# A change to a kernel

A Trainium2 kernel in raw Bass. Each change is traced through the code before it is run; then its result is given, and at the end why.

## The inputs

From the reference program:

~~~python
kernel_name = 'mk_conv_seq_d1_conv_nhwc768_1b4fcf'
_drawn_inputs = setup_inputs
def setup_inputs(seed: int = 0):
    np.random.seed(seed)
    _w = jnp.asarray
    def _rec_inputs():
        import jax
        import jax.numpy as jnp
        _gk = jax.random.key(seed)
        x = -4.65e-05 + 0.9999 * jax.random.normal(jax.random.fold_in(_gk, 1), (4, 128, 128, 768), jnp.float32)
        return x
    x = _rec_inputs()
    def _L0_conv_setup():
        import jax, jax.numpy as jnp
        import numpy as np
        HIDDEN = 768
        NUM_BLOCKS = 8
        BLOCK = HIDDEN // NUM_BLOCKS
        FACTOR = 1
        LAMBDA = 0.01
        SCALE = 0.02
        def _softshrink(v, lam):
            return jnp.sign(v) * jnp.maximum(jnp.abs(v) - lam, 0.0)
        key = jax.random.key(seed)
        k0, k1, k2, k3, k4 = jax.random.split(key, 5)
        B, H, W, C = (4, 128, 128, HIDDEN)
        x = jax.random.normal(k0, (B, H, W, C), dtype=jnp.float32)
        w1 = SCALE * jax.random.normal(k1, (2, NUM_BLOCKS, BLOCK, BLOCK * FACTOR), dtype=jnp.float32)
        b1 = SCALE * jax.random.normal(k2, (2, NUM_BLOCKS, BLOCK * FACTOR), dtype=jnp.float32)
        w2 = SCALE * jax.random.normal(k3, (2, NUM_BLOCKS, BLOCK * FACTOR, BLOCK), dtype=jnp.float32)
        b2 = SCALE * jax.random.normal(k4, (2, NUM_BLOCKS, BLOCK), dtype=jnp.float32)
        return {'x': x, 'w1': w1, 'b1': b1, 'w2': w2, 'b2': b2}
    _L0_conv_all = _L0_conv_setup()
    _L0_conv_in = {k: v for k, v in _L0_conv_all.items() if k in ('w1', 'b1', 'w2', 'b2', )}
    del _L0_conv_all
    return {
        "x": x,
        "L0_conv_w1": _L0_conv_in["w1"],
        "L0_conv_b1": _L0_conv_in["b1"],
        "L0_conv_w2": _L0_conv_in["w2"],
        "L0_conv_b2": _L0_conv_in["b2"],
    }
def setup_inputs(seed=0):
    import zlib
    import numpy as np
    out = dict(_drawn_inputs(seed))
    spreads = {}
    factors = {'L0_conv_b1': 8.0}
    for name, (base, spread) in spreads.items():
        noise = np.random.default_rng([zlib.crc32(name.encode()), seed]).standard_normal(out[name].shape)
        drawn = base * np.exp(spread * noise) if base else spread * noise
        out[name] = jnp.asarray(drawn.astype(out[name].dtype))
    for name, factor in factors.items():
        out[name] = (out[name] * factor).astype(out[name].dtype)
    return out
~~~

## The kernel

This version passes the check below. Parts that the changes do not touch are left out, as marked.

~~~python
from contextlib import ExitStack
import numpy as np
import concourse.bass as bass
from concourse import mybir
F32 = mybir.dt.float32
F32R = mybir.dt.float32r
ALU = mybir.AluOpType
ACT = mybir.ActivationFunctionType
IMAGES, SIZE, HIDDEN, BLOCKS = 4, 128, 768, 8
BLOCK = HIDDEN // BLOCKS
UNITS = IMAGES * BLOCKS
HALF = SIZE // 2
LAMBDA = 0.01
FW_EVEN, FW_ODD, FH, IH, IH_FIRST, FLIP_RE, FLIP_IM, IW_COS, IW_SIN = (slice(SIZE * i, SIZE * (i + 1)) for i in range(9))
GROUPS = [(1, 2, 3, 4), (0, None, HALF, None)] + [tuple(range(k, k + 4)) for k in range(5, HALF - 3, 4)]
GROUPS += [(HALF - 3, HALF - 2, HALF - 1, None)]
NS = len(GROUPS)
REAL = 1
PITCH = SIZE + 4
TILE_ROWS = 3 * SIZE // 4
MIDDLE = TILE_ROWS // 2
THIRD = BLOCK // 3
SPREAD = SIZE // 4
A_ROWS = 4
NA = TILE_ROWS // A_ROWS
CHUNK = 4
NQ = BLOCK // CHUNK
RING = 4
BATCH = 2
F_SLOTS = [(0, HALF + 1), (HALF + 1, SIZE)]
PIECES = [(1, 11), (12, 23), (24, 35), (36, 47)]
NP = len(PIECES)
FOLD_ROWS = 6
NFOLD = 2 * NP
A_ORDER = [g for t in range(NP) for b in range(3) for g in ((t, b), (2 * NP - 1 - t, b))]
def group_rows(t, b):
    if t < NP:
        return [12 * t + 3 * i + b for i in range(A_ROWS)]
    return [j if j < TILE_ROWS else MIDDLE for j in (12 * t + 3 * i + 3 - b for i in range(A_ROWS))]
# ... lines 40 to 58 left out
    last = spread[SPREAD // 2:]
    if b == 0:
        last = last[-1:] + last[:-1]
    return spread[:SPREAD // 2] + own + last
EARLY = 18
INNER = (48, 81)
SEGMENTS = [(0, 0, BLOCK, 0, 0), (0, BLOCK, SIZE, 1, 0), (1, 0, HALF, 1, SIZE - BLOCK), (1, HALF, SIZE, 0, 0),
            (2, 0, BLOCK - HALF, 0, HALF), (2, BLOCK - HALF, SIZE, 1, 0)]
W2_COLUMNS = [tile * 2 * BLOCK for tile, *_ in SEGMENTS]
NEGATED = [(BLOCK, SIZE, 0), (0, HALF, 2 * BLOCK), (BLOCK - HALF, HALF, 4 * BLOCK), (HALF, SIZE, 4 * BLOCK)]
# ... lines 69 to 91 left out
    parts = [even * scale, odd * scale, fh[slot_rows()], ih[:, sum_rows(1)], ih[:, sum_rows(0)], (np.eye(SIZE) + flip) / 2, (np.eye(SIZE) - flip) / 2,
             iw_cos * scale, iw_sin * scale]
    return np.concatenate(parts, axis=1).astype(np.float32)
def fourier_mlp(nc, x, w1, b1, w2, b2, dft, out):
    with ExitStack() as ctx:
        def sb(name, shape, dtype=F32):
            return ctx.enter_context(nc.sbuf_tensor(name, shape, dtype))
        def sem(name):
            return ctx.enter_context(nc.semaphore(name))
        xs = [sb(f"x{i}", [SIZE, TILE_ROWS, SIZE]) for i in range(2)]
        spectrum = sb("spectrum", [SIZE, SIZE * PITCH])
        U = spectrum[:, :].rearrange("p (s j) -> p s j", j=PITCH)
        whole = [sb(f"whole{i}", [SIZE, 2, SIZE, 2]) for i in range(2)]
# ... lines 105 to 110 left out
        sums_high, sums_low = (sb(f"sums_{x}", [SIZE, RING, SIZE, CHUNK], F32R) for x in ("high", "low"))
# ... lines 112 to 120 left out
        LOW_ROW = 32
# ... lines 122 to 126 left out
        psum = ctx.enter_context(nc.psum_tensor("psum", [SIZE, 8, 512], F32))
        def bank(i, p=SIZE, n=512):
            return psum[0:p, i, 0:n]
        E_BANKS, F_BANKS = 3, [0, 1, 7]
        AHEAD = 2
        def bank_a(at):
            return bank(2 + at if at < AHEAD else 4 + at % 4)
        def banks_b(s):
            return 6 if s == 1 else 0
        def bank_b(s, k):
# ... lines 137 to 144 left out
        def rows_d(s):
            return 8 if None not in GROUPS[s] else 6
        def parts_d(s):
            return bank_d(s).rearrange("p q c -> p c q")[:, :, 0:rows_d(s)]
        bank_flip = bank(0, SIZE, 2 * BLOCK).rearrange("p (k c) -> p k c", k=2)
        def bank_e(q):
            return bank(4 + q % E_BANKS).rearrange("p (c h) -> p h c", h=SIZE)
        def bank_f(q):
            return bank(F_BANKS[q % len(F_BANKS)] if q < NQ - 1 else 0).rearrange("p (h c) -> p h c", c=CHUNK)
        def spread_sums(q):
            first = bank_f(q)[:, 0]
            return bass.AP(first.tensor, first.offset, [first.ap[0], [(SIZE - SPREAD // 2) * CHUNK, 2], [CHUNK, SPREAD // 2], [1, CHUNK]])
        def spread_part(t, q):
            b, c = divmod(q * CHUNK, THIRD)
            second = (MIDDLE, MIDDLE + 2, MIDDLE + 1)[b]
            first = t[:, b, BLOCK + c:BLOCK + c + CHUNK]
            return bass.AP(first.tensor, first.offset, [first.ap[0], [(second - b) * SIZE, 2], [3 * SIZE, SPREAD // 2], [1, CHUNK]])
        x_loaded = [[sem(f"x_loaded{i}_{p}") for p in range(NP)] for i in range(2)]
        half_set, x_halved = sem("half_set"), sem("x_halved")
# ... lines 164 to 166 left out
        W_LOADS = 7 + 3 * len(SEGMENTS) + 3
        W_SIGNS = 2 + len(NEGATED)
# ... lines 169 to 173 left out
        u_zeroed = sem("u_zeroed")
        early_gathered, first_halved = sem("early_gathered"), sem("first_halved")
        whole_gathered, halved_gathered = sem("whole_gathered"), sem("halved_gathered")
        a_done, evens_copied, odds_copied = sem("a_done"), sem("evens_copied"), sem("odds_copied")
        b_done, b_copied = sem("b_done"), sem("b_copied")
        c_done, relu_done = sem("c_done"), sem("relu_done")
        d_done, excess_done, shrunk = sem("d_done"), sem("excess_done"), sem("shrunk")
        b2_split, seeded = sem("b2_split"), sem("seeded")
        flip_done, flip_copied = sem("flip_done"), sem("flip_copied")
        e_done, high_copied, low_copied = sem("e_done"), sem("high_copied"), sem("low_copied")
        f_done, f_added = sem("f_done"), sem("f_added")
        pool_steps, dve_sums = sem("pool_steps"), sem("dve_sums")
        unfold_even, unfolded = sem("unfold_even"), sem("unfolded")
        block = ctx.enter_context(nc.Block())
        PAIRS = UNITS // 2
        UNROLL = 2
        PER_IMAGE = BLOCKS // 2
# ... lines 191 to 194 left out
        def mirrored(t, lo, hi):
            return t[:, TILE_ROWS - hi:TILE_ROWS - lo + 1, :][:, ::-1, :]
# ... lines 197 to 213 left out
        TRANSFERS = [14] + [12] * (NP - 1)
        def columns(s):
            return [k for k, kw in enumerate(GROUPS[s]) if kw is not None]
        def first_parts(lo, hi):
            j = 2 + 2 * GROUPS[0][0]
            return U[:, lo:hi, j:j + 8].rearrange("p s (y c r) -> p c y s r", y=2, c=2)
        def pairs(s):
            return 1 if GROUPS[s][1] is None else 2
        def evict_views(g):
            (t, b), (own, spread) = g, group_slots(*g)
            j = 2 if t < NP else 4
            third = U[b * THIRD:(b + 1) * THIRD, spread:spread + A_ROWS, j:j + SIZE]
            if g == (2 * NP - 1, 0):
                return U[0:BLOCK, own:own + A_ROWS - 1, j:j + SIZE], U[0:BLOCK, HALF:HALF + 1, 2:SIZE + 2], third
            return U[0:BLOCK, own:own + A_ROWS, j:j + SIZE], third
        @block.sync
        def _(sp):
            def load_piece(m, par, p):
                for tile, image in transfers(xs[par], pixels(x, m, par), p):
                    sp.dma_start(tile, image).then_inc(x_loaded[par][p], 16)
            def load_w(m, par):
                blk = (m % PER_IMAGE) * 2 + par
                def put(dst, src):
                    sp.dma_start(dst, src).then_inc(w_loaded[par], 16)
                put(w1_whole[par][0:BLOCK], w1[:, blk].rearrange("r i o -> i r o"))
                for t, lo, rows in ((w1_whole, BLOCK, slice(HALF, BLOCK)), (w1_halved, 0, slice(0, HALF)),
                                    (w1_halved, HALF, slice(0, HALF))):
                    for half in range(2):
                        put(t[par][lo:lo + rows.stop - rows.start, half], w1[half ^ 1, blk, rows])
                for (tile, lo, hi, r, c), col in zip(SEGMENTS, W2_COLUMNS):
                    rows = slice(c, c + hi - lo)
                    for half in range(2):
                        put(w2t[par][lo:hi, col + half * BLOCK:col + (half + 1) * BLOCK], w2[half ^ r, blk, rows])
                    with nc.allow_non_contiguous_dma(reason="a bias on each partition"):
                        put(b1t[par][lo:hi, tile:tile + 1], b1[r, blk, rows].unsqueeze(1))
                put(b2_rows[par][:, :, :], b2[:, blk].partition_broadcast(SIZE))
                for row in (0, LOW_ROW):
                    put(b2t[par][row:row + 1, :].rearrange("p (r c) -> p r c", r=2), b2[:, blk].unsqueeze(0))
            def store_piece(m, par, p):
                sp.wait_ge(unfolded, (m * 2 + par) * NP + (p + 1))
                for tile, image in transfers(xs[par], pixels(out, m, par), p):
                    sp.dma_start(image, tile).then_inc(x_stored[par][p], 16)
            sp.dma_start(mats[:, :], dft[:, 0:7 * SIZE]).then_inc(mats_loaded, 16)
            sp.dma_start(excess[:, :, :].rearrange("p a b -> p (a b)")[:, 0:2 * SIZE],
                         dft[:, 7 * SIZE:]).then_inc(iw_loaded, 16)
            for p in range(NP):
                load_piece(0, 0, p)
            load_w(0, 0)
            for p in range(NP):
                load_piece(0, 1, p)
            load_w(0, 1)
            with sp.Fori(0, PAIRS - 1) as m:
                for par in range(2):
                    for p in range(NP + 1):
                        if p < NP:
                            store_piece(m, par, p)
                        if p > 0:
                            sp.wait_ge(x_stored[par][p - 1], (m + 1) * (16 * TRANSFERS[p - 1]))
                            load_piece(m + 1, par, p - 1)
                        if p == 0:
                            load_w(m + 1, par)
            for par in range(2):
                for p in range(NP):
                    store_piece(PAIRS - 1, par, p)
            for par in range(2):
                for p in range(NP):
                    sp.wait_ge(x_stored[par][p], PAIRS * (16 * TRANSFERS[p]))
        @block.gpsimd
        def _(pool):
            def fold(m, par):
                t = xs[par]
                steps = (m * 2 + par - 1) * (2 * NFOLD)
                for i in range(NFOLD):
                    lo, hi = max(i * FOLD_ROWS, 1), i * FOLD_ROWS + (FOLD_ROWS - 1)
                    if i % 2 == 0:
                        pool.wait_ge(x_loaded[par][i // 2], (m + 1) * (16 * TRANSFERS[i // 2]))
                    up, down, twice = t[:, lo:hi + 1, :], mirrored(t, lo, hi), doubled[:, 0:hi + 1 - lo]
                    if i > 0:
                        pool.wait_ge(x_folded[par], m * NFOLD + i)
                    else:
                        ends, odd, twice_odd = t[:, 0:MIDDLE + 1:MIDDLE, 0:BLOCK], t[:, MIDDLE, BLOCK:], doubled[:, FOLD_ROWS - 1, BLOCK:]
                        pool.tensor_tensor(ends, ends, ends, ALU.add)
                        pool.tensor_tensor(twice_odd, odd, odd, ALU.add)
                        pool.tensor_tensor(t[:, 0, BLOCK:], t[:, 0, BLOCK:], odd, ALU.add)
                    pool.tensor_tensor(twice, down, down, ALU.add).then_inc(pool_steps, 1)
                    pool.tensor_tensor(up, up, down, ALU.add).then_inc(pool_steps, 1)
                    pool.wait_ge(pool_steps, steps + 2 * (i + 1))
                    if i == 0:
                        pool.tensor_tensor(odd, t[:, 0, BLOCK:], twice_odd, ALU.subtract)
                    pool.tensor_tensor(down, up, twice, ALU.subtract).then_inc(x_folded[par], 1)
            def halve(n, par):
                part = xs[par][:, :, BLOCK:]
                pool.wait_ge(a_done, n * NA + NA)
                pool.tensor_tensor(part, part, half[:, :].unsqueeze(2).broadcast_to([SIZE, TILE_ROWS, THIRD]),
                                   ALU.mult).then_inc(x_halved, 1)
            pool.memset(half[:, :], 0.5).then_inc(half_set, 1)
            pool.wait_ge(half_set, 1)
            halve(0, 0)
            fold(0, 1)
            with pool.Fori(1, PAIRS) as m:
                for par in range(2):
                    pool.wait_ge(x_folded[1 - par], (m + par) * NFOLD)
                    halve(m * 2 + par - 1, 1 - par)
                    fold(m, par)
            halve(UNITS - 1, 1)
        @block.scalar
        def _(act):
            def gather_whole(s):
                w, j = whole[s % 2], 2 + 2 * GROUPS[s][0]
                if s == REAL:
                    re, im = (U[:, :, j:j + 2].rearrange("p s k -> p k s") for j in (2, SIZE + 2))
                    act.activation(w[0:BLOCK, :, :, 0], re[0:BLOCK], ACT.Copy)
                    act.activation(w[BLOCK:SIZE, :, :, 0], im[HALF:BLOCK], ACT.Copy).then_inc(whole_gathered, 1)
                elif s == 0:
                    parts = first_parts(*INNER)
                    act.activation(w[0:BLOCK, :, slice(*INNER)], parts[0:BLOCK, 0], ACT.Copy)
                    act.activation(w[BLOCK:SIZE, :, slice(*INNER)], parts[HALF:BLOCK, 1], ACT.Copy).then_inc(whole_gathered, 1)
                elif GROUPS[s][3] is None:
                    act.activation(w[0:BLOCK, 0], U[0:BLOCK, :, j:j + 2], ACT.Copy)
                    act.activation(w[BLOCK:SIZE, 0], U[HALF:BLOCK, :, j + 2:j + 4], ACT.Copy)
                    act.activation(w[0:BLOCK, 1, :, 0], U[0:BLOCK, :, j + 4], ACT.Copy)
                    act.activation(w[BLOCK:SIZE, 1, :, 0], U[HALF:BLOCK, :, j + 5], ACT.Copy).then_inc(whole_gathered, 1)
                else:
                    parts = U[:, :, j:j + 8].rearrange("p s (y c r) -> p c y s r", y=2, c=2)
# ... lines 338 to 363 left out
                    act.wait_ge(shrunk, n * NS + s)
                act.activation(excess[:, :, 0:rows_d(s)], parts_d(s), ACT.Relu, bias=over[:, 0:1]).then_inc(excess_done, 1)
            def forward(n):
                for at in range(0, NA, 2):
                    act.wait_ge(a_done, n * NA + (at + 1))
                    src = bank_a(at).rearrange("p (s j) -> p s j", s=A_ROWS)
                    rows, third = evict_views(A_ORDER[at])
                    act.activation(rows, src[0:BLOCK], ACT.Copy)
                    act.activation(third, src[BLOCK:], ACT.Copy).then_inc(evens_copied, 1)
            def negate(m, par, k):
                act.wait_ge(w_loaded[par], (m + 1) * W_LOADS * 16)
                parts = [w1_whole[par][BLOCK:SIZE, 0], w1_halved[par][:, 0]]
                parts += [w2t[par][lo:hi, col:col + BLOCK] for lo, hi, col in NEGATED]
                for part in parts[2 * k:2 * k + 2]:
                    act.activation(part, part, ACT.Copy, scale=-1.0).then_inc(w_negated, 1)
            def layers(m, par, n, last):
                act.wait_ge(u_zeroed, n + 2)
                act.wait_ge(evens_copied, n * (NA // 2) + NA // 2)
                act.wait_ge(odds_copied, n * (NA // 2) + NA // 2)
                gather_whole(0)
                act.wait_ge(w_loaded[par], (m + 1) * W_LOADS * 16)
                gather_halved(1)
                gather_whole(1)
                for k in range(NS // 2 + 2):
                    odd, even = 2 * k + 1, 2 * k + 2
                    if k > 0 and odd < NS:
                        act.wait_ge(b_done, n * NS + (odd - 1))
                        gather_whole(odd)
                    if k > 0:
                        hide(par, n, even - 4)
                    if k > 1:
                        exceed(n, odd - 4)
                    if k > 0 and odd - 2 < NS:
                        hide(par, n, odd - 2)
                    if k > 0 and odd < NS:
                        gather_halved(odd)
                    if 0 <= k - NS // 4 < W_SIGNS // 2 and not last:
                        negate(m + par, 1 - par, k - NS // 4)
                    if even < NS:
                        act.wait_ge(b_done, n * NS + (even - 1))
                        gather_whole(even)
                    if k > 0:
                        exceed(n, even - 4)
                    if even < NS:
                        gather_halved(even)
                act.wait_ge(flip_done, n + 1)
                act.activation(U[:, 0:BLOCK, SIZE + 2:].rearrange("p c k -> p k c"), bank_flip,
                               ACT.Copy).then_inc(flip_copied, 1)
            def inverse(n):
                for q in range(NQ):
                    act.wait_ge(e_done, n * NQ + (q + 1))
                    act.activation(sums_high[:, q % RING], bank_e(q), ACT.Copy).then_inc(high_copied, 1)
            def turn(loop, last=False):
                for unit in range(2 * UNROLL):
                    m, par = loop * UNROLL + unit // 2, unit % 2
                    n = m * 2 + par
                    forward(n)
                    layers(m, par, n, last and unit == 2 * UNROLL - 1)
                    inverse(n)
            for k in range(W_SIGNS // 2):
                negate(0, 0, k)
            with act.Fori(0, PAIRS // UNROLL - 1) as loop:
                turn(loop)
            turn(PAIRS // UNROLL - 1, last=True)
        @block.vector
        def _(dve):
            dve.memset(over[:, :], -LAMBDA).then_inc(padding_set, 1)
# ... lines 431 to 441 left out
            for i, (lo, hi) in enumerate(PIECES):
# ... lines 443 to 450 left out
                if i == 0:
                    dve.scalar_tensor_tensor(odd, odd, -2.0, t[:, 0, BLOCK:], op0=ALU.mult, op1=ALU.add)
                dve.scalar_tensor_tensor(down, down, -2.0, up, op0=ALU.mult, op1=ALU.add).then_inc(x_folded[0], 2)
            dve.memset(U[0:BLOCK, HALF + 1:SIZE, 2:4], 0.0).then_inc(u_zeroed, 1)
            def unfold_step(n, par, k):
                x_unit, (lo, hi) = xs[par], PIECES[k // 2]
                up, down = x_unit[:, lo:hi + 1, :], mirrored(x_unit, lo, hi)
                if k == 0:
                    dve.wait_ge(f_added, n * NQ + NQ)
                even, odd = x_unit[:, 0, BLOCK:], x_unit[:, MIDDLE, BLOCK:]
                if k % 2 == 0:
                    if k == 0:
                        dve.tensor_tensor(even, even, odd, ALU.add)
                    dve.tensor_tensor(up, up, down, ALU.add).then_inc(unfold_even, 1)
                else:
                    dve.wait_ge(unfold_even, n * NP + (k // 2 + 1))
# ... lines 467 to 469 left out
            def split_bias(m, par, k):
                n = m * 2 + par
                if k == 0:
                    dve.wait_ge(w_loaded[par], (m + 1) * W_LOADS * 16)
                    dve.tensor_copy(b2_parts[0:1, :], b2t[par][0:1, :]).then_inc(b2_split, 1)
                elif k == 1:
                    dve.tensor_copy(b2_high[LOW_ROW:, :], b2t[par][LOW_ROW:, :]).then_inc(b2_split, 1)
                else:
                    dve.wait_ge(b2_split, n * 3 + 2)
                    dve.tensor_tensor(b2_parts[LOW_ROW:LOW_ROW + 1, :], b2t[par][LOW_ROW:, :], b2_high[LOW_ROW:, :],
                                      ALU.subtract).then_inc(b2_split, 1)
            def forward(n):
                dve.memset(U[0:BLOCK, 0:HALF + 1, SIZE + 2:SIZE + 4], 0.0).then_inc(u_zeroed, 1)
                for at in range(1, NA, 2):
                    dve.wait_ge(a_done, n * NA + (at + 1))
                    src = bank_a(at).rearrange("p (s j) -> p s j", s=A_ROWS)
                    views = evict_views(A_ORDER[at])
                    if len(views) == 3:
                        dve.tensor_copy(views[0], src[0:BLOCK, 0:A_ROWS - 1])
                        dve.tensor_copy(views[1], src[0:BLOCK, A_ROWS - 1:])
                    else:
                        dve.tensor_copy(views[0], src[0:BLOCK])
                    dve.tensor_copy(views[-1], src[BLOCK:]).then_inc(odds_copied, 1)
                    if at in (EARLY - 1, EARLY + 1):
                        dve.wait_ge(evens_copied, n * (NA // 2) + EARLY // 2)
                        dve.wait_ge(odds_copied, n * (NA // 2) + EARLY // 2)
                        lo, hi = (0, INNER[0]) if at < EARLY else (INNER[1], SIZE)
                        parts = first_parts(lo, hi)
                        dve.tensor_copy(whole[0][0:BLOCK, :, lo:hi], parts[0:BLOCK, 0])
                        dve.tensor_copy(whole[0][BLOCK:SIZE, :, lo:hi], parts[HALF:BLOCK, 1]).then_inc(early_gathered, 1)
                        for y in range(2):
                            dve.tensor_copy(halved[0][y * HALF:(y + 1) * HALF, lo:hi], parts[0:HALF, 1, y])
                dve.wait_ge(evens_copied, n * (NA // 2) + NA // 2)
                dve.wait_ge(odds_copied, n * (NA // 2) + NA // 2)
                parts = first_parts(*INNER)
                dve.tensor_copy(halved[0][0:HALF, slice(*INNER)], parts[0:HALF, 1, 0])
                dve.tensor_copy(halved[0][HALF:SIZE, slice(*INNER)], parts[0:HALF, 1, 1]).then_inc(first_halved, 1)
            def mix(n, s):
                dve.wait_ge(b_done, n * NS + (s + 1))
                dve.tensor_copy(mixed[s % 2][:, 0:pairs(s)], both_b(s)[:, 0:pairs(s)]).then_inc(b_copied, 1)
# ... lines 510 to 519 left out
            def seed(par, n, s):
                k = rows_d(s) // 2
                dve.wait_ge(shrunk, n * NS + (s - 1))
                dve.tensor_copy(bank_d(s).rearrange("p (k r) c -> p k r c", r=2)[:, 0:k],
                                b2_rows[par][:, :, :].unsqueeze(1).broadcast_to([SIZE, k, 2, BLOCK])).then_inc(seeded, 1)
            def layers(m, par, n, first, last):
                mix(n, 0)
                for k in range(1, NS // 2 + 2):
                    odd, even = 2 * k - 1, 2 * k
                    if odd < NS:
                        mix(n, odd)
                    hide_middle(par, n, even - 2)
                    if k <= 2 * NP and not first:
                        unfold_step(n - 1, 1 - par, k - 1)
                    if k > 1:
                        shrink(n, odd - 2)
                    if odd < NS:
                        hide_middle(par, n, odd)
                    if 1 < k and odd < NS:
                        seed(par, n, odd)
                    if even < NS:
                        mix(n, even)
                    shrink(n, even - 2)
                    if even < NS:
                        seed(par, n, even)
                    if 0 <= k - NS // 4 < 3 and not last:
                        split_bias(m + par, 1 - par, k - NS // 4)
            def inverse(par, n):
                x_unit = xs[par]
                for batch in range(0, NQ + BATCH, BATCH):
                    for q in range(batch, batch + BATCH):
                        if q < NQ:
                            dve.wait_ge(high_copied, n * NQ + (q + 1))
                            dve.tensor_tensor(sums_low[:, q % RING], bank_e(q), sums_high[:, q % RING],
                                              ALU.subtract).then_inc(low_copied, 1)
                    for q in range(batch - BATCH, batch):
                        if q >= 0:
                            dve.wait_ge(f_done, n * NQ + (q + 1))
                            part = x_unit[:, :, q * CHUNK:(q + 1) * CHUNK]
                            dve.scalar_tensor_tensor(part, part, 0.5, bank_f(q)[:, SPREAD // 2:SIZE - SPREAD // 2], op0=ALU.mult, op1=ALU.add)
                            part = spread_part(x_unit, q)
                            if q == 0:
                                dve.wait_ge(x_halved, n + 1)
                            dve.tensor_tensor(part, part, spread_sums(q), ALU.add).then_inc(f_added, 1)
            def turn(loop, first=False, last=False):
                for unit in range(2 * UNROLL):
                    m, par = loop * UNROLL + unit // 2, unit % 2
                    n = m * 2 + par
                    forward(n)
                    layers(m, par, n, first and unit == 0, last and unit == 2 * UNROLL - 1)
                    inverse(par, n)
            for k in range(3):
                split_bias(0, 0, k)
            turn(0, first=True)
            with dve.Fori(1, PAIRS // UNROLL - 1) as loop:
                turn(loop)
            turn(PAIRS // UNROLL - 1, last=True)
            for k in range(2 * NP):
                unfold_step(UNITS - 1, 1, k)
        @block.tensor
        def _(pe):
            def mat(columns):
                return mats[:, columns]
            def stage_a(m, par, n, first, end):
                for at, g in list(enumerate(A_ORDER))[first:end]:
                    if at % (NA // NP) == 0:
                        pe.wait_ge(x_folded[par], m * NFOLD + 2 * (at // (NA // NP) + 1))
                    if at >= AHEAD + 4:
                        pe.wait_ge(odds_copied if at % 2 else evens_copied, n * (NA // 2) + (at // 2 - 1))
                    if at == 3:
                        pe.wait_ge(f_added, n * NQ)
                    for i, j in enumerate(group_rows(*g)):
                        last = pe.matmul(bank_a(at)[:, i * SIZE:(i + 1) * SIZE], xs[par][:, j, :],
                                         mat(FW_EVEN if g[0] < NP else FW_ODD), start=True, stop=True)
                        if j == MIDDLE:
                            last = pe.matmul(bank_a(at)[0:BLOCK, i * SIZE:(i + 1) * SIZE], xs[par][:, j, 0:BLOCK],
                                             mat(FW_EVEN), start=True, stop=True)
                    last.then_inc(a_done, 1)
            def wait_banks_b(n, s):
                if s == 0:
                    pe.wait_ge(f_added, n * NQ)
                elif s >= 2:
                    pe.wait_ge(b_copied, n * NS + (s if s > 2 else 1))
            def stage_b_whole(par, n, s):
                if s == 0:
                    pe.wait_ge(w_negated, (n + 1) * W_SIGNS)
                    pe.wait_ge(early_gathered, n * 2 + 2)
                if s % 2 == 0:
                    wait_banks_b(n, s)
                pe.wait_ge(whole_gathered, n * NS + (s + 1))
                for k in columns(s):
                    last = pe.matmul(bank_b(s, k), whole[s % 2][:, k // 2, :, k % 2], w1_whole[par][:, :, :].rearrange("p r o -> p (r o)"),
# ... lines 612 to 614 left out
            def stage_b_halved(par, n, s):
# ... lines 616 to 628 left out
                if s % 2 == 0:
                    last.then_inc(b_done, 1)
            def stage_c(n, s):
                pe.wait_ge(b_copied, n * NS + (s + 1))
                if s >= 1:
                    pe.wait_ge(relu_done, n * (2 * NS) + 2 * s)
                    pe.wait_ge(middle_done, n * NS + s)
                for i in range(pairs(s)):
                    flat = mixed[s % 2][:, i].rearrange("p y o -> p (y o)")
                    out = [bank_c[:, 0, i], middle_c[:, i], bank_c[:, 1, i]]
                    for tile in range(3 if i + 2 in columns(s) else 2):
                        last = pe.matmul(out[tile], flat[:, tile * SIZE:(tile + 1) * SIZE], mat(FH), start=True, stop=True)
                last.then_inc(c_done, 1)
# ... lines 642 to 678 left out
            def stage_e(n, q):
                if q == 0:
                    pe.wait_ge(shrunk, n * NS + NS)
                    pe.wait_ge(flip_copied, n + 1)
                if q >= E_BANKS:
                    pe.wait_ge(low_copied, n * NQ + (q - E_BANKS + 1))
                for i in range(CHUNK):
                    last = pe.matmul(bank_e(q)[:, :, i], U[:, q * CHUNK + i, 4:], mat(IH_FIRST if q * CHUNK < THIRD else IH), start=True, stop=True)
                last.then_inc(e_done, 1)
            def stage_f(n, q):
                pe.wait_ge(low_copied, n * NQ + (q + 1))
                if q == NQ - 1:
                    pe.wait_ge(f_added, n * NQ + (NQ - 2))
                elif q >= len(F_BANKS):
                    pe.wait_ge(f_added, n * NQ + (q - len(F_BANKS) + 1))
                for j, (lo, hi) in enumerate(F_SLOTS):
                    high, low, out = sums_high[:, q % RING, lo:hi], sums_low[:, q % RING, lo:hi], bank_f(q)[:, lo:hi]
                    pe.matmul(out, iw_high[:, j], high, start=True, stop=False)
                    pe.matmul(out, iw_high[:, j], low, start=False, stop=False)
                    last = pe.matmul(out, iw_low[:, j], high, start=False, stop=True)
                last.then_inc(f_done, 1)
            def layers(par, n):
                for k in range(NS // 2 + 2):
                    odd, even = 2 * k - 1, 2 * k
                    if 0 < odd < NS:
                        stage_b_whole(par, n, odd)
                    if k > 0:
                        stage_c(n, even - 2)
                    if k > 1:
                        stage_d_outer(par, n, odd - 2)
                    if 0 < odd < NS:
                        stage_c(n, odd)
                    if k > 0:
                        if even >= NS:
                            flip(n)
                        start_d(n, even - 2)
                        stage_d_outer(par, n, even - 2)
                    if odd == 1:
                        start_d(n, odd)
                    if even < NS:
                        stage_b_whole(par, n, even)
                    if even < NS:
                        stage_b_halved(par, n, even)
                    if k > 0:
                        stage_d_middle(par, n, even - 2)
                    if 0 < odd < NS:
                        if odd > 1:
                            start_d(n, odd)
                        stage_d_middle(par, n, odd)
                    if odd + 2 < NS:
                        stage_b_halved(par, n, odd + 2)
            def inverse(n):
                for batch in range(0, NQ + BATCH, BATCH):
                    for q in range(batch, batch + BATCH):
                        if q < NQ:
                            stage_e(n, q)
                    for q in range(batch - BATCH, batch):
                        if q >= 0:
                            stage_f(n, q)
            pe.wait_ge(iw_split, 2)
            pe.wait_ge(mats_loaded, 16)
            pe.wait_ge(padding_set, 5)
            with pe.Fori(0, PAIRS // UNROLL) as loop:
                for unit in range(2 * UNROLL):
                    m, par = loop * UNROLL + unit // 2, unit % 2
                    n = m * 2 + par
                    stage_a(m, par, n, AHEAD if unit else 0, NA)
                    layers(par, n)
                    if unit + 1 < 2 * UNROLL:
                        stage_a(m + par, 1 - par, n + 1, 0, AHEAD)
                    inverse(n)
INPUTS = ["x", "L0_conv_w1", "L0_conv_b1", "L0_conv_w2", "L0_conv_b2"]
def kernel(**inputs):
    import concourse.bacc as bacc
    from concourse.bass_utils import run_bass_kernel_spmd
    nc = bacc.Bacc("TRN2", target_bir_lowering=False, num_devices=1, dynamic_dma_scratch_size=1024)
    arrays = {name: np.ascontiguousarray(inputs[name]) for name in INPUTS}
    arrays["dft"] = constants()
    args = [nc.dram_tensor(name, a.shape, F32, kind="ExternalInput").ap() for name, a in arrays.items()]
    out = nc.dram_tensor("out", arrays["x"].shape, F32, kind="ExternalOutput").ap()
    fourier_mlp(nc, *args, out)
    result = run_bass_kernel_spmd(nc, [arrays], core_ids=[0])
    return result.results[0]["out"]
~~~

## The check

Each version is built for the chip and then run in the instruction-level simulator with its race detector on. The run must end, and the outputs must be finite and agree with the reference within bounds. A version can fail by a data race, a semaphore race, a deadlock, NaN or inf, wrong values, a read of memory that it has not written, or a refusal by the build. The simulator fills memory that was never written with NaN and refuses most reads of bytes that still belong to an earlier tile.

## Change 1, to the kernel above

~~~diff
--- before.py
+++ after.py
@@ -27,6 +27,8 @@
 NQ = BLOCK // CHUNK
 RING = 4
 BATCH = 2
+LATE = 2
+NF = NQ - LATE
 F_SLOTS = [(0, HALF + 1), (HALF + 1, SIZE)]
 PIECES = [(1, 11), (12, 23), (24, 35), (36, 47)]
 NP = len(PIECES)
@@ -60,6 +62,8 @@
     if b == 0:
         last = last[-1:] + last[:-1]
     return spread[:SPREAD // 2] + own + last
+A_ACT = [at for at in range(NA) if at % 2 == 0 or at == NA - 3]
+A_DVE = [at for at in range(NA) if at not in A_ACT]
 EARLY = 18
 INNER = (48, 81)
 SEGMENTS = [(0, 0, BLOCK, 0, 0), (0, BLOCK, SIZE, 1, 0), (1, 0, HALF, 1, SIZE - BLOCK), (1, HALF, SIZE, 0, 0),
@@ -150,7 +154,7 @@
         def bank_e(q):
             return bank(4 + q % E_BANKS).rearrange("p (c h) -> p h c", h=SIZE)
         def bank_f(q):
-            return bank(F_BANKS[q % len(F_BANKS)] if q < NQ - 1 else 0).rearrange("p (h c) -> p h c", c=CHUNK)
+            return bank(F_BANKS[q % len(F_BANKS)] if q < NF else 2 + q - NF).rearrange("p (h c) -> p h c", c=CHUNK)
         def spread_sums(q):
             first = bank_f(q)[:, 0]
             return bass.AP(first.tensor, first.offset, [first.ap[0], [(SIZE - SPREAD // 2) * CHUNK, 2], [CHUNK, SPREAD // 2], [1, CHUNK]])
@@ -174,14 +178,14 @@
         u_zeroed = sem("u_zeroed")
         early_gathered, first_halved = sem("early_gathered"), sem("first_halved")
         whole_gathered, halved_gathered = sem("whole_gathered"), sem("halved_gathered")
-        a_done, evens_copied, odds_copied = sem("a_done"), sem("evens_copied"), sem("odds_copied")
+        a_done, act_copied, dve_copied = sem("a_done"), sem("act_copied"), sem("dve_copied")
         b_done, b_copied = sem("b_done"), sem("b_copied")
         c_done, relu_done = sem("c_done"), sem("relu_done")
         d_done, excess_done, shrunk = sem("d_done"), sem("excess_done"), sem("shrunk")
         b2_split, seeded = sem("b2_split"), sem("seeded")
         flip_done, flip_copied = sem("flip_done"), sem("flip_copied")
         e_done, high_copied, low_copied = sem("e_done"), sem("high_copied"), sem("low_copied")
-        f_done, f_added = sem("f_done"), sem("f_added")
+        f_done, f_added, f_late_added = sem("f_done"), sem("f_added"), sem("f_late_added")
         pool_steps, dve_sums = sem("pool_steps"), sem("dve_sums")
         unfold_even, unfolded = sem("unfold_even"), sem("unfolded")
         block = ctx.enter_context(nc.Block())
@@ -325,9 +329,7 @@
                     act.activation(w[0:BLOCK, :, :, 0], re[0:BLOCK], ACT.Copy)
                     act.activation(w[BLOCK:SIZE, :, :, 0], im[HALF:BLOCK], ACT.Copy).then_inc(whole_gathered, 1)
                 elif s == 0:
-                    parts = first_parts(*INNER)
-                    act.activation(w[0:BLOCK, :, slice(*INNER)], parts[0:BLOCK, 0], ACT.Copy)
-                    act.activation(w[BLOCK:SIZE, :, slice(*INNER)], parts[HALF:BLOCK, 1], ACT.Copy).then_inc(whole_gathered, 1)
+                    act.activation(w[0:BLOCK, :, slice(*INNER)], first_parts(*INNER)[0:BLOCK, 0], ACT.Copy).then_inc(whole_gathered, 1)
                 elif GROUPS[s][3] is None:
                     act.activation(w[0:BLOCK, 0], U[0:BLOCK, :, j:j + 2], ACT.Copy)
                     act.activation(w[BLOCK:SIZE, 0], U[HALF:BLOCK, :, j + 2:j + 4], ACT.Copy)
@@ -364,12 +366,12 @@
                     act.wait_ge(shrunk, n * NS + s)
                 act.activation(excess[:, :, 0:rows_d(s)], parts_d(s), ACT.Relu, bias=over[:, 0:1]).then_inc(excess_done, 1)
             def forward(n):
-                for at in range(0, NA, 2):
+                for at in A_ACT:
                     act.wait_ge(a_done, n * NA + (at + 1))
                     src = bank_a(at).rearrange("p (s j) -> p s j", s=A_ROWS)
                     rows, third = evict_views(A_ORDER[at])
                     act.activation(rows, src[0:BLOCK], ACT.Copy)
-                    act.activation(third, src[BLOCK:], ACT.Copy).then_inc(evens_copied, 1)
+                    act.activation(third, src[BLOCK:], ACT.Copy).then_inc(act_copied, 1)
             def negate(m, par, k):
                 act.wait_ge(w_loaded[par], (m + 1) * W_LOADS * 16)
                 parts = [w1_whole[par][BLOCK:SIZE, 0], w1_halved[par][:, 0]]
@@ -378,8 +380,8 @@
                     act.activation(part, part, ACT.Copy, scale=-1.0).then_inc(w_negated, 1)
             def layers(m, par, n, last):
                 act.wait_ge(u_zeroed, n + 2)
-                act.wait_ge(evens_copied, n * (NA // 2) + NA // 2)
-                act.wait_ge(odds_copied, n * (NA // 2) + NA // 2)
+                act.wait_ge(act_copied, (n + 1) * len(A_ACT))
+                act.wait_ge(dve_copied, (n + 1) * len(A_DVE))
                 gather_whole(0)
                 act.wait_ge(w_loaded[par], (m + 1) * W_LOADS * 16)
                 gather_halved(1)
@@ -413,18 +415,22 @@
                 for q in range(NQ):
                     act.wait_ge(e_done, n * NQ + (q + 1))
                     act.activation(sums_high[:, q % RING], bank_e(q), ACT.Copy).then_inc(high_copied, 1)
-            def turn(loop, last=False):
-                for unit in range(2 * UNROLL):
-                    m, par = loop * UNROLL + unit // 2, unit % 2
-                    n = m * 2 + par
-                    forward(n)
-                    layers(m, par, n, last and unit == 2 * UNROLL - 1)
-                    inverse(n)
+            def body(loop, unit, last=False):
+                m, par = loop * UNROLL + (unit + 1) // 2, (unit + 1) % 2
+                n = m * 2 + par
+                inverse(n - 1)
+                forward(n)
+                layers(m, par, n, last)
             for k in range(W_SIGNS // 2):
                 negate(0, 0, k)
+            forward(0)
+            layers(0, 0, 0, False)
             with act.Fori(0, PAIRS // UNROLL - 1) as loop:
-                turn(loop)
-            turn(PAIRS // UNROLL - 1, last=True)
+                for unit in range(2 * UNROLL):
+                    body(loop, unit)
+            for unit in range(2 * UNROLL - 1):
+                body(PAIRS // UNROLL - 1, unit, last=unit == 2 * UNROLL - 2)
+            inverse(UNITS - 1)
         @block.vector
         def _(dve):
             dve.memset(over[:, :], -LAMBDA).then_inc(padding_set, 1)
@@ -456,7 +462,8 @@
                 x_unit, (lo, hi) = xs[par], PIECES[k // 2]
                 up, down = x_unit[:, lo:hi + 1, :], mirrored(x_unit, lo, hi)
                 if k == 0:
-                    dve.wait_ge(f_added, n * NQ + NQ)
+                    dve.wait_ge(f_added, n * NF + NF)
+                    dve.wait_ge(f_late_added, n * LATE + LATE)
                 even, odd = x_unit[:, 0, BLOCK:], x_unit[:, MIDDLE, BLOCK:]
                 if k % 2 == 0:
                     if k == 0:
@@ -480,7 +487,7 @@
                                       ALU.subtract).then_inc(b2_split, 1)
             def forward(n):
                 dve.memset(U[0:BLOCK, 0:HALF + 1, SIZE + 2:SIZE + 4], 0.0).then_inc(u_zeroed, 1)
-                for at in range(1, NA, 2):
+                for at in A_DVE:
                     dve.wait_ge(a_done, n * NA + (at + 1))
                     src = bank_a(at).rearrange("p (s j) -> p s j", s=A_ROWS)
                     views = evict_views(A_ORDER[at])
@@ -489,19 +496,20 @@
                         dve.tensor_copy(views[1], src[0:BLOCK, A_ROWS - 1:])
                     else:
                         dve.tensor_copy(views[0], src[0:BLOCK])
-                    dve.tensor_copy(views[-1], src[BLOCK:]).then_inc(odds_copied, 1)
+                    dve.tensor_copy(views[-1], src[BLOCK:]).then_inc(dve_copied, 1)
                     if at in (EARLY - 1, EARLY + 1):
-                        dve.wait_ge(evens_copied, n * (NA // 2) + EARLY // 2)
-                        dve.wait_ge(odds_copied, n * (NA // 2) + EARLY // 2)
+                        dve.wait_ge(act_copied, n * len(A_ACT) + EARLY // 2)
+                        dve.wait_ge(dve_copied, n * len(A_DVE) + EARLY // 2)
                         lo, hi = (0, INNER[0]) if at < EARLY else (INNER[1], SIZE)
                         parts = first_parts(lo, hi)
                         dve.tensor_copy(whole[0][0:BLOCK, :, lo:hi], parts[0:BLOCK, 0])
                         dve.tensor_copy(whole[0][BLOCK:SIZE, :, lo:hi], parts[HALF:BLOCK, 1]).then_inc(early_gathered, 1)
                         for y in range(2):
                             dve.tensor_copy(halved[0][y * HALF:(y + 1) * HALF, lo:hi], parts[0:HALF, 1, y])
-                dve.wait_ge(evens_copied, n * (NA // 2) + NA // 2)
-                dve.wait_ge(odds_copied, n * (NA // 2) + NA // 2)
+                dve.wait_ge(act_copied, (n + 1) * len(A_ACT))
+                dve.wait_ge(dve_copied, (n + 1) * len(A_DVE))
                 parts = first_parts(*INNER)
+                dve.tensor_copy(whole[0][BLOCK:SIZE, :, slice(*INNER)], parts[HALF:BLOCK, 1]).then_inc(early_gathered, 1)
                 dve.tensor_copy(halved[0][0:HALF, slice(*INNER)], parts[0:HALF, 1, 0])
                 dve.tensor_copy(halved[0][HALF:SIZE, slice(*INNER)], parts[0:HALF, 1, 1]).then_inc(first_halved, 1)
             def mix(n, s):
@@ -544,50 +552,63 @@
                         seed(par, n, even)
                     if 0 <= k - NS // 4 < 3 and not last:
                         split_bias(m + par, 1 - par, k - NS // 4)
+            def add(par, n, q):
+                x_unit = xs[par]
+                dve.wait_ge(f_done, n * NQ + (q + 1))
+                part = x_unit[:, :, q * CHUNK:(q + 1) * CHUNK]
+                dve.scalar_tensor_tensor(part, part, 0.5, bank_f(q)[:, SPREAD // 2:SIZE - SPREAD // 2], op0=ALU.mult, op1=ALU.add)
+                part = spread_part(x_unit, q)
+                if q == 0:
+                    dve.wait_ge(x_halved, n + 1)
+                dve.tensor_tensor(part, part, spread_sums(q), ALU.add).then_inc(f_added if q < NF else f_late_added, 1)
             def inverse(par, n):
-                x_unit = xs[par]
-                for batch in range(0, NQ + BATCH, BATCH):
+                for batch in range(0, NQ, BATCH):
                     for q in range(batch, batch + BATCH):
-                        if q < NQ:
-                            dve.wait_ge(high_copied, n * NQ + (q + 1))
-                            dve.tensor_tensor(sums_low[:, q % RING], bank_e(q), sums_high[:, q % RING],
-                                              ALU.subtract).then_inc(low_copied, 1)
+                        dve.wait_ge(high_copied, n * NQ + (q + 1))
+                        dve.tensor_tensor(sums_low[:, q % RING], bank_e(q), sums_high[:, q % RING],
+                                          ALU.subtract).then_inc(low_copied, 1)
                     for q in range(batch - BATCH, batch):
                         if q >= 0:
-                            dve.wait_ge(f_done, n * NQ + (q + 1))
-                            part = x_unit[:, :, q * CHUNK:(q + 1) * CHUNK]
-                            dve.scalar_tensor_tensor(part, part, 0.5, bank_f(q)[:, SPREAD // 2:SIZE - SPREAD // 2], op0=ALU.mult, op1=ALU.add)
-                            part = spread_part(x_unit, q)
-                            if q == 0:
-                                dve.wait_ge(x_halved, n + 1)
-                            dve.tensor_tensor(part, part, spread_sums(q), ALU.add).then_inc(f_added, 1)
-            def turn(loop, first=False, last=False):
-                for unit in range(2 * UNROLL):
-                    m, par = loop * UNROLL + unit // 2, unit % 2
-                    n = m * 2 + par
-                    forward(n)
-                    layers(m, par, n, first and unit == 0, last and unit == 2 * UNROLL - 1)
-                    inverse(par, n)
+                            add(par, n, q)
+            def forward_next(n, m, par):
+                forward(n)
+                for q in range(NF, NQ):
+                    add(1 - par, n - 1, q)
+            def body(loop, unit, last=False):
+                m, par = loop * UNROLL + (unit + 1) // 2, (unit + 1) % 2
+                n = m * 2 + par
+                inverse(1 - par, n - 1)
+                forward_next(n, m, par)
+                layers(m, par, n, False, last)
             for k in range(3):
                 split_bias(0, 0, k)
-            turn(0, first=True)
-            with dve.Fori(1, PAIRS // UNROLL - 1) as loop:
-                turn(loop)
-            turn(PAIRS // UNROLL - 1, last=True)
+            forward(0)
+            layers(0, 0, 0, True, False)
+            with dve.Fori(0, PAIRS // UNROLL - 1) as loop:
+                for unit in range(2 * UNROLL):
+                    body(loop, unit)
+            for unit in range(2 * UNROLL - 1):
+                body(PAIRS // UNROLL - 1, unit, last=unit == 2 * UNROLL - 2)
+            inverse(1, UNITS - 1)
+            for q in range(NF, NQ):
+                add(1, UNITS - 1, q)
             for k in range(2 * NP):
                 unfold_step(UNITS - 1, 1, k)
         @block.tensor
         def _(pe):
             def mat(columns):
                 return mats[:, columns]
-            def stage_a(m, par, n, first, end):
+            def stage_a(m, par, n, first, end, end_of=None):
                 for at, g in list(enumerate(A_ORDER))[first:end]:
                     if at % (NA // NP) == 0:
                         pe.wait_ge(x_folded[par], m * NFOLD + 2 * (at // (NA // NP) + 1))
                     if at >= AHEAD + 4:
-                        pe.wait_ge(odds_copied if at % 2 else evens_copied, n * (NA // 2) + (at // 2 - 1))
-                    if at == 3:
-                        pe.wait_ge(f_added, n * NQ)
+                        if at % 2 == 0:
+                            pe.wait_ge(act_copied, n * len(A_ACT) + (at // 2 - 1))
+                        else:
+                            pe.wait_ge(dve_copied, n * len(A_DVE) + (at // 2 - 1))
+                    if at == 3 and end_of is not None:
+                        pe.wait_ge(f_added, end_of * NF + (NF - 1))
                     for i, j in enumerate(group_rows(*g)):
                         last = pe.matmul(bank_a(at)[:, i * SIZE:(i + 1) * SIZE], xs[par][:, j, :],
                                          mat(FW_EVEN if g[0] < NP else FW_ODD), start=True, stop=True)
@@ -597,13 +618,13 @@
                     last.then_inc(a_done, 1)
             def wait_banks_b(n, s):
                 if s == 0:
-                    pe.wait_ge(f_added, n * NQ)
+                    pe.wait_ge(f_added, n * NF)
                 elif s >= 2:
                     pe.wait_ge(b_copied, n * NS + (s if s > 2 else 1))
             def stage_b_whole(par, n, s):
                 if s == 0:
                     pe.wait_ge(w_negated, (n + 1) * W_SIGNS)
-                    pe.wait_ge(early_gathered, n * 2 + 2)
+                    pe.wait_ge(early_gathered, (n + 1) * 3)
                 if s % 2 == 0:
                     wait_banks_b(n, s)
                 pe.wait_ge(whole_gathered, n * NS + (s + 1))
@@ -630,6 +651,8 @@
                     last.then_inc(b_done, 1)
             def stage_c(n, s):
                 pe.wait_ge(b_copied, n * NS + (s + 1))
+                if s == 0:
+                    pe.wait_ge(f_late_added, n * LATE)
                 if s >= 1:
                     pe.wait_ge(relu_done, n * (2 * NS) + 2 * s)
                     pe.wait_ge(middle_done, n * NS + s)
@@ -687,10 +710,8 @@
                 last.then_inc(e_done, 1)
             def stage_f(n, q):
                 pe.wait_ge(low_copied, n * NQ + (q + 1))
-                if q == NQ - 1:
-                    pe.wait_ge(f_added, n * NQ + (NQ - 2))
-                elif q >= len(F_BANKS):
-                    pe.wait_ge(f_added, n * NQ + (q - len(F_BANKS) + 1))
+                if len(F_BANKS) <= q < NF:
+                    pe.wait_ge(f_added, n * NF + (q - len(F_BANKS) + 1))
                 for j, (lo, hi) in enumerate(F_SLOTS):
                     high, low, out = sums_high[:, q % RING, lo:hi], sums_low[:, q % RING, lo:hi], bank_f(q)[:, lo:hi]
                     pe.matmul(out, iw_high[:, j], high, start=True, stop=False)
@@ -728,25 +749,35 @@
                     if odd + 2 < NS:
                         stage_b_halved(par, n, odd + 2)
             def inverse(n):
-                for batch in range(0, NQ + BATCH, BATCH):
+                for batch in range(0, NQ, BATCH):
                     for q in range(batch, batch + BATCH):
-                        if q < NQ:
-                            stage_e(n, q)
+                        stage_e(n, q)
                     for q in range(batch - BATCH, batch):
                         if q >= 0:
                             stage_f(n, q)
+            def late(n):
+                for q in range(NF, NQ):
+                    stage_f(n, q)
+            def body(loop, unit):
+                m, par = loop * UNROLL + unit // 2, unit % 2
+                n = m * 2 + par
+                layers(par, n)
+                stage_a(m + par, 1 - par, n + 1, 0, AHEAD)
+                inverse(n)
+                stage_a(m + par, 1 - par, n + 1, AHEAD, NA, end_of=n)
+                late(n)
             pe.wait_ge(iw_split, 2)
             pe.wait_ge(mats_loaded, 16)
             pe.wait_ge(padding_set, 5)
-            with pe.Fori(0, PAIRS // UNROLL) as loop:
+            stage_a(0, 0, 0, 0, NA)
+            with pe.Fori(0, PAIRS // UNROLL - 1) as loop:
                 for unit in range(2 * UNROLL):
-                    m, par = loop * UNROLL + unit // 2, unit % 2
-                    n = m * 2 + par
-                    stage_a(m, par, n, AHEAD if unit else 0, NA)
-                    layers(par, n)
-                    if unit + 1 < 2 * UNROLL:
-                        stage_a(m + par, 1 - par, n + 1, 0, AHEAD)
-                    inverse(n)
+                    body(loop, unit)
+            for unit in range(2 * UNROLL - 1):
+                body(PAIRS // UNROLL - 1, unit)
+            layers(1, UNITS - 1)
+            inverse(UNITS - 1)
+            late(UNITS - 1)
 INPUTS = ["x", "L0_conv_w1", "L0_conv_b1", "L0_conv_w2", "L0_conv_b2"]
 def kernel(**inputs):
     import concourse.bacc as bacc
~~~

### Trace

1. The diff, in order.
- LATE=2 and NF=NQ-2 are added; A_ACT and A_DVE split the eviction indices.
- `bank_f`: q<NF keeps F_BANKS, while q=NF and NF+1 go to banks 2 and 3.
- evens_copied and odds_copied become act_copied and dve_copied; f_late_added is new.
- ACT `gather_whole(0)` loses its lower half, which DVE `forward` takes with a third early_gathered increment.
- ACT `forward` and `layers` use the new lists and counts; ACT is re-rolled as inverse(n-1), forward(n), layers(n).
- DVE: unfold waits, forward counts, `add`, `inverse` without its trailing batch, late adds after the next forward.
- PE: stage_a waits and `end_of`, wait_banks_b, early_gathered count, stage_c wait, stage_f waits, `inverse` without its trailing batch, `late`, re-rolled loop.

2. Sizes. BLOCK=96, NQ=24, NF=22, TILE_ROWS=96, NA=24. A_ACT = 0,2,...,20,21,22 (13 entries). A_DVE = 1,3,...,19,23 (11). at=21 is group (4,1). The three-view group (7,0) is at=1, still on DVE, so ACT's two-name unpacking of `evict_views` holds.

3. Do the stage_a reuse waits name the right copies? `bank_a`: 0→2, 1→3, 2→6, 3→7, 4→4, 5→5, 6→6. at=6 waits act_copied n*13+2, the copies of 0 and 2; the previous user of bank 6 is 2. at=21 waits dve_copied n*11+9, copies 1..17; 17 used bank 5. at=22 waits act 10, evens through 18. at=23 waits dve 10, odds through 19. All four match.

4. Early gathers. At at=17 DVE waits act n*13+9 (0..16) and dve n*11+9 (1..17), as many copies as before. The third gather follows full waits of 13 and 11. PE waits (n+1)*3 on early_gathered plus whole_gathered n*NS+1, so both halves of whole[0] are covered before stage_b_whole(0). Could DVE overwrite whole[0] while unit n-1's stage B still reads it? DVE has waited for a_done of unit n, issued after layers(n-1) on PE, and matmuls complete in program order. That is ordered.

5. Trip counts. PAIRS=16, UNROLL=2. PE runs 7*4+3=31 bodies, n=0..30, then layers, inverse and late of 31. ACT and DVE bodies run n=1..28 in the loop and 29..31 after it, each starting with inverse(n-1), closed by inverse(31). Counts per unit: f_added 22, f_late_added 2, and unfold waits n*22+22 and n*2+2. These agree.

6. Late F banks. stage_f(22) and stage_f(23) write banks 2 and 3, which stage_a(n+1) used at at=0 and 1. at=6 waited for copy 0, and at=7 waits dve n'*11+2, which includes copy 1. Both precede `late(n)` in PE order. Afterwards stage_c(n+1,0) waits f_late_added (n+1)*2, and stage_a(n+2,0..1) comes after it. The lines assigning bank_c and bank_d are left out, so other users of banks 2 and 3 cannot be read. B banks start at 6 or 0.

7. Removed from PE `inverse`: the trailing batch with stage_f(22) and stage_f(23). Its waits included `low_copied, n * NQ + 24`, which had stood before the remaining stage_a groups. What orders those groups now? The end of `inverse(n)` at batch=22 issues stage_e(22), stage_e(23), stage_f(20), stage_f(21).
- stage_e(22): bank 4+22%3=5, waits low_copied n*24+20.
- stage_e(23): bank 4+23%3=6, waits low_copied n*24+21.
- stage_f(20): low_copied n*24+21, f_added n*22+18.
- stage_f(21): low_copied n*24+22, f_added n*22+19.

8. The next instructions are stage_a(n+1, AHEAD=2, ...). For at=2, `bank_a(2)` is bank 4+2=6. Waits at at=2: `at % 6 == 0` false; `at >= 6` false; `at == 3` false. There is no wait. Its four matmuls with start=True fill all 512 columns of bank 6.

9. Is bank 6 free by then through some other wait? Its contents are bank_e(23). ACT reads it with `act.activation(sums_high[:, 3], bank_e(q), ACT.Copy)` after e_done n*24+24, then DVE in `tensor_tensor(sums_low..., bank_e(q), ...)`, giving low_copied n*24+24. The largest low_copied value PE has waited for is n*24+22. Does f_added n*22+19 imply more? DVE order is sub 20, sub 21, add 18, add 19, sub 22, sub 23, add 20, add 21. f_added 19 is reached by add 18, before sub 22 and sub 23. It does not imply them. x_folded comes from GpSimd and says nothing of bank 6.

10. at=3 waits f_added n*22+21, which is add 20, after sub 23. That covers bank 7 (F q=20), bank 5 (E q=22) and bank 6 for everything from at=3 onward. at=2 stands one group before it. So the first body (n=0) already has PE writing bank 6 while nothing orders ACT's and DVE's reads of bank 6 before it. The Trainium skill states that a PE write against another engine's read of one bank and quadrant collides and is not arbitrated.

11. Is it also likely in time? After stage_f(21) PE goes straight to at=2. DVE still needs ACT's copy of q=23, sub 22 and sub 23, and PE's release for f(21) came already at sub 21. Only the matmuls of e(22), e(23), f(20) and f(21) lie between. The overlap is real, besides being unordered.

12. Remaining places. Ring slots: high(q) follows e_done(q), and stage_e(q) is issued after stage_f(q-4), so slots hold; `late` precedes the next stage_e. U is rewritten by forward(n+1) only after e_done 24 was observed through each engine's own inverse. Deadlock: at=3 needs adds 0..20, which need f_done 21, already issued; the late adds follow forward(n+1), whose a_done values do not depend on late(n). No cycle appears. bank_f(21) is bank 0, guarded by wait_banks_b f_added (n+1)*22.

13. Weighing: the waits in the printed lines leave stage_a at=2 unordered against both reads of bank_e(23) in bank 6, in every unit up to 30. No deadlock or build refusal was found ahead of it; wrong numbers could follow, but the detector should meet the unordered PSUM access first. Forecast: data race on bank 6.

Verdict before the run: it fails with a data race (chance of passing: 4 in 100).

### Result

The version failed with a data race.

~~~text
PsumBankConflict: PSUM bank conflict (core 0): Activation READ(psum) and the earlier PE WRITE(psum) both use PSUM bank 6, partitions 0-31, and nothing orders them: the earlier instruction is PE instruction #702 and engine Activation is only synchronized with PE instructions through #686.
Prior Instruction I-9031 :  PE Matmult out=[dt.float32@psum_set+3456:[[4096, 128], [1, 128]]] in=[dt.float32@mats_set:[[896, 128], [1, 128]], dt.float32@x1_set+1280:[[12288, 128], [1, 128]]] start_tensor_calc=True stop_tensor_calc=True tile_size=(128, 128) tile_position=(0, 0)  update:S[a_done]++1
Current Instruction I-2127 : ACT Activation wait:S[e_done]>=R[Activation_tmp_2124] out=[dt.float32r@sums_high_set+1536:[[2048, 128], [1, 512]]] in=[dt.float32@psum_set+3072:[[4096, 128], [1, 128], [128, 4]], 0, 1, 0] func=ActivationFunctionType.Copy  update:S[high_copied]++1
~~~

## Trying a fix

Steps 8 to 10 found it: psum+3456 with row 10 of x1 is `stage_a` at=2, fourth matmul, in bank 6; the Activation reading psum+3072 into sums_high+1536, slot 3, is q=23. A repair must make at=2 wait for `low_copied` of q=23, which follows both reads.

~~~diff
--- before.py
+++ after.py
@@ -608,4 +608,6 @@
                         else:
                             pe.wait_ge(dve_copied, n * len(A_DVE) + (at // 2 - 1))
+                    if at == AHEAD and end_of is not None:
+                        pe.wait_ge(low_copied, end_of * NQ + NQ)
                     if at == 3 and end_of is not None:
                         pe.wait_ge(f_added, end_of * NF + (NF - 1))
~~~

The 24th `low_copied` of the unit follows DVE's read of bank 6 and, through `high_copied`, ACT's. Reaching it needs only stage_e(23) and adds 18 and 19, all fed by PE work already issued, so no cycle forms. Later `low_copied` waits count fewer increments, all in DVE order. The remaining risk is a second fault around banks 2 and 3, whose other users are partly left out; the printed waits appear to cover them. Chance of passing: 84 in 100.

The patched version passed the check.

The pass confirms the wait at `at == AHEAD` (the patched version was not run on a chip). It cures the fault by adding a wait to at=2 alone; at=3 already waited for add 20, which follows the reads of q=23. "A repair must make at=2 wait for `low_copied`" is too strict: the `f_added` wait of at=3, moved up to at=2, would order it after both reads as well. "Later `low_copied` waits count fewer increments" is false: stage_f(23) counts as many, the next unit's waits more, all in DVE order. What the forecast says of banks 2 and 3 rests partly on left-out lines.

## Why change 1 failed

The Trainium skill's PSUM page gives the rule: a PE write and an ACT or VectorE read of one bank and quadrant at once collide without arbitration. Before the change, the trailing stage_f(23) waited `low_copied` n*NQ+24 ahead of at=2. On a chip, overlapping accesses could raise an error and return wrong reads; a write that came first would overwrite sums not yet read.

The trace in hindsight. Steps 7 to 10 decided it, and they hold: at=2 writes its bank with no wait, while PE has waited for `low_copied` n*24+22 at most.

Step 11 is wrong in one clause, "PE's release for f(21) came already at sub 21": stage_f(21) also waits f_added n*22+19, which is add 18, and DVE issues that after subtraction 21. The finding does not depend on it, since subtractions 22 and 23 still follow add 18.

Step 6 could not read other users of banks 2 and 3. The patched version leaves the late banks there and passes, which settles that doubt for the simulator only.

To carry over. When matmuls are moved later on PE, list the semaphore waits that move with them, and for each instruction now issued ahead of them check the other engines' last reads and writes of the bank it overwrites; where nothing else orders the write after those, put a wait before it, not one group after it, or let it write a different bank that is free.
